# A change to a kernel

A Trainium2 kernel in Tile for eight cores. Each change is traced through the code before it is run; then its result is given, and at the end why.

## The inputs

From the reference program:

~~~python
kernel_name = 'mk_cond_resid_d2_seqx_r2_bfb44b'
_drawn_inputs = setup_float32
def setup_float32(seed: int=0):
    np.random.seed(seed)
    _w = jnp.asarray
    def _rec_inputs():
        import jax
        import jax.numpy as jnp
        _rk = jax.random.key(0)
        x = 7.22e-05 + 1 * jax.random.normal(jax.random.fold_in(_rk, 1), (16, 512, 1024), jnp.float32)
        _lenS = 512 - jax.random.randint(jax.random.fold_in(_rk, 7), (16,), 0, max(1, 512 // 4) + 1, jnp.int32)
        _lenS2 = 512 - jax.random.randint(jax.random.fold_in(_rk, 8), (16,), 0, max(1, 512 // 4) + 1, jnp.int32)
        cond_2048 = jax.random.bernoulli(jax.random.fold_in(_rk, 11), 0.5063, (16, 1024)).astype(jnp.float32)
        return (x, cond_2048)
    x, cond_2048 = _rec_inputs()
    def _L0_cond_setup():
        import jax, jax.numpy as jnp
        import numpy as np
        NH = 8
        NEG = -1e+30
        key = jax.random.key(0)
        k1, k2, k3, k4 = jax.random.split(key, 4)
        B, D, T = (4, 512, 1024)
        x = jax.random.normal(k1, (B, D, T), dtype=jnp.float32)
        mask = jax.random.randint(k2, (B, T), 0, 2).astype(jnp.float32)
        lim = float(np.sqrt(6.0 / (D + D)))
        Wq = jax.random.uniform(k3, (D, D), dtype=jnp.float32, minval=-lim, maxval=lim)
        Wo = jax.random.uniform(k4, (D, D), dtype=jnp.float32, minval=-lim, maxval=lim)
        return {'x': x, 'mask': mask, 'Wq': Wq, 'Wo': Wo}
    _L0_cond_all = _L0_cond_setup()
    _L0_cond_in = {k: v for k, v in _L0_cond_all.items() if k in ('Wq', 'Wo')}
    del _L0_cond_all
    def _L1_cond_setup():
        import jax, jax.numpy as jnp
        import numpy as np
        key = jax.random.key(0)
        k1, k2, k3 = jax.random.split(key, 3)
        B, L, D, K = (4, 2048, 1024, 4)
        x = jax.random.normal(k1, (B, L, D), dtype=jnp.float32)
        w = jax.random.normal(k2, (K, 1, D), dtype=jnp.float32) * 0.1
        b = jax.random.normal(k3, (D,), dtype=jnp.float32) * 0.1
        return {'x': x, 'w': w, 'b': b}
    _L1_cond_all = _L1_cond_setup()
    _L1_cond_in = {k: v for k, v in _L1_cond_all.items() if k in ('b',)}
    del _L1_cond_all
    return {'x': x, 'cond_2048': cond_2048, 'L0_cond_Wq': _L0_cond_in['Wq'], 'L0_cond_Wo': _L0_cond_in['Wo'], 'L1_cond_b': _L1_cond_in['b']}
def setup_float32(seed=0):
    import zlib
    import numpy as np
    out = dict(_drawn_inputs(seed))
    spreads = {}
    factors = {}
    for name, (base, spread) in spreads.items():
        noise = np.random.default_rng([zlib.crc32(name.encode()), seed]).standard_normal(out[name].shape)
        drawn = base * np.exp(spread * noise) if base else spread * noise
        out[name] = jnp.asarray(drawn.astype(out[name].dtype))
    for name, factor in factors.items():
        out[name] = (out[name] * factor).astype(out[name].dtype)
    return out
def setup_inputs():
    return {k: jnp.asarray(v).astype(jnp.bfloat16) for k, v in setup_float32(0).items()}
~~~

## The kernel

This version passes the check below. Parts that the changes do not touch are left out, as marked.

~~~python
from collections import defaultdict
from contextlib import ExitStack, nullcontext
import ml_dtypes
import numpy as np
from concourse import bass, mybir
from concourse.libnrt import CoreAddress, logical_to_physical_core_id
from concourse.replica_groups import get_dma_mask_from_physical
BF = mybir.dt.bfloat16
F32 = mybir.dt.float32
I32 = mybir.dt.uint32
ET = mybir.EngineType
ALU = mybir.AluOpType
ACTF = mybir.ActivationFunctionType
AX = mybir.AxisListType
D, T, NH, DK, K = 512, 1024, 8, 64, 16
NQ = 576
HQ = NQ // 2
WIN = 112
NW = 5
WROWS = [112, 112, 112, 112, 64]
N = 127
QLO, QHI = (0, 320), (320, 576)
QBLK = ([(0, 128), (128, 64), (192, 128)], [(320, 128), (448, 128)])
SMEAN = QLO[1] - 1
CBLK = ([0, 1, 2], [2, 3, 4])
def input_shard_spec():
    return {}
def _consts():
# ... lines 29 to 31 left out
    FT = np.zeros((128, 128))
# ... lines 33 to 41 left out
    GA = np.concatenate([al[:, None] * np.cos(a2), -al[:, None] * np.sin(a2)], 0)
    GB = np.concatenate([-al[:, None] * np.sin(a2), -al[:, None] * np.cos(a2)], 0)
# ... lines 44 to 46 left out
    CW = np.zeros((18, 128))
# ... lines 48 to 50 left out
    CV = np.zeros((18, 128))
# ... lines 52 to 61 left out
def _general(tc, nc, x, cond, Wq, Wo, bias, out):
    with ExitStack() as es:
        g1 = es.enter_context(tc.tile_pool(name="g1", bufs=1))
        g2 = es.enter_context(tc.tile_pool(name="g2", bufs=2))
        pS = es.enter_context(tc.tile_pool(name="gpS", bufs=2, space=bass.MemoryType.PSUM))
        pM = es.enter_context(tc.tile_pool(name="gpM", bufs=4, space=bass.MemoryType.PSUM))
        zd = nc.dram_tensor("zd", [15 + D, T], F32)
        idn = g1.tile([128, 128], BF, name="gid")
        nc.sync.dma_start(out=idn[:], in_=nc.inline_tensor(np.eye(128).astype(ml_dtypes.bfloat16), name="eye_g")[:, :])
        one = g1.tile([1, 128], BF, name="gone")
        nc.vector.memset(one[:], 1.0)
        zr = g1.tile([15, T], F32, name="gzr")
        nc.vector.memset(zr[:], 0.0)
        nc.sync.dma_start(out=zd[0:15, :], in_=zr[:])
        def over(dst, row):
            for c in range(2):
                p = pM.tile([128, 512], F32, name="gm", tag="gm")
                nc.tensor.matmul(p[:], lhsT=one[:], rhs=row[0:1, 512 * c:512 * c + 512], start=True, stop=True)
                nc.vector.tensor_copy(dst[:, 512 * c:512 * c + 512], p[:])
        taps = g1.tile([128, K, T], BF, name="gtaps")
        bia = g1.tile([128, T], F32, name="gbia")
        for k in range(K):
            row = g2.tile([1, T], BF, name="grow")
            nc.sync.dma_start(out=row[:], in_=cond[k:k + 1, :])
            over(taps[:, k, :], row)
        row = g2.tile([1, T], BF, name="grow")
# ... lines 88 to 90 left out
        for n, W in (("q", Wq), ("o", Wo)):
            w = g2.tile([128, 4, 512], BF, name="gw")
            nc.sync.dma_start(out=w[:], in_=W.rearrange("(o p) i -> p o i", p=128))
            wT.append(g1.tile([128, 4, 512], BF, name=f"gw{n}T"))
            for j in range(4):
                p = pM.tile([128, 512], BF, name="gm", tag="gm")
# ... lines 97 to 100 left out
        with tc.For_i(0, 16, 1) as i:
            xs = g1.tile([128, 4, T], BF, name="gx")
            nc.sync.dma_start(out=xs[:], in_=x[bass.ds(i, 1), :, :].rearrange("o (j p) t -> p (o j) t", p=128))
            row = g1.tile([1, T], BF, name="gc")
            nc.sync.dma_start(out=row[:], in_=cond[bass.ds(i, 1), :])
            rr = g1.tile([8, 128], BF, name="grr")
            nc.sync.dma_start(out=rr[:], in_=cond[bass.ds(i, 1), :].rearrange("o (k p) -> (o k) p", p=128))
            p = pM.tile([128, 8], BF, name="gm", tag="gm")
            nc.tensor.transpose(p[:], rr[:], idn[0:8, 0:8])
            rq = g1.tile([128, 8], F32, name="grq")
            nc.vector.tensor_copy(rq[:], p[:])
            c8 = g1.tile([128, T], F32, name="gc8")
            cn = g1.tile([128, T], F32, name="gcn")
# ... lines 114 to 117 left out
            qn = g1.tile([128, 8, 512], BF, name="gqn")
            qT = g1.tile([128, 4, T], BF, name="gqT")
            for t in range(8):
                p = pM.tile([128, 512], F32, name="gm", tag="gm")
# ... lines 122 to 124 left out
            for o in range(4):
                for c in range(2):
                    p = pM.tile([128, 512], F32, name="gm", tag="gm")
# ... lines 128 to 130 left out
            cx = g1.tile([128, 8, 512], BF, name="gcx")
            for h in range(NH):
                r = slice(64 * (h % 2), 64 * (h % 2) + 64)
                for t in range(8):
                    ps = pS.tile([128, 2, 512], F32, name="gs")
                    for c in range(2):
                        nc.tensor.matmul(ps[:, c, :], lhsT=qT[r, h // 2, 128 * t:128 * t + 128], rhs=qT[r, h // 2, 512 * c:512 * c + 512], start=True, stop=True)
                    lg = g2.tile([128, T], F32, name="glg")
# ... lines 139 to 141 left out
                    mx = g2.tile([128, 1], F32, name="gmx")
                    nc.vector.tensor_reduce(mx[:], lg[:], axis=AX.X, op=ALU.max)
                    nc.vector.tensor_scalar(mx[:], mx[:], -1.0, None, op0=ALU.mult)
                    e = g2.tile([128, T], BF, name="ge")
                    sm = g2.tile([128, 1], F32, name="gsm")
                    nc.scalar.activation(e[:], lg[:], ACTF.Exp, bias=mx[:], accum_out=sm[:])
                    nc.vector.reciprocal(sm[:], sm[:])
                    pt = pM.tile([128, 8, 128], BF, name="gm", tag="gm")
                    for k in range(8):
                        nc.tensor.transpose(pt[:, k, :], e[:, 128 * k:128 * k + 128], idn[:])
                    eT = g2.tile([128, 8, 128], BF, name="geT")
                    nc.vector.tensor_copy(eT[:], pt[:])
                    p = pM.tile([128, 64], F32, name="gm", tag="gm")
# ... lines 155 to 157 left out
            cT = g1.tile([128, 4, T], BF, name="gcT")
            for j in range(4):
                pt = pM.tile([128, 8, 128], BF, name="gm", tag="gm")
# ... lines 161 to 163 left out
            z = g1.tile([128, 4, T], F32, name="gz")
            for o in range(4):
                for c in range(2):
                    p = pM.tile([128, 512], F32, name="gm", tag="gm")
# ... lines 168 to 171 left out
            for o in range(4):
                nc.vector.tensor_tensor(z[:, o, :], z[:, o, :], bia[:], op=ALU.add)
                for k in range(K):
                    zk = g2.tile([128, T], F32, name="gzk")
# ... lines 176 to 178 left out
                y = g2.tile([128, T], BF, name="gy")
                nc.vector.tensor_copy(y[:], z[:, o, :])
                nc.sync.dma_start(out=out[bass.ds(i, 1), 128 * o:128 * o + 128, :].rearrange("o p t -> p (o t)"), in_=y[:])
def kernel(tc, ins, outs):
# ... lines 183 to 185 left out
    SYNC = lambda: mybir.DependencyInfo(mybir.DependencyClass.Sync, mybir.DependencyReason.DATA)
    with ExitStack() as es:
        cp = es.enter_context(tc.tile_pool(name="const", bufs=1))
        wk = es.enter_context(tc.tile_pool(name="work", bufs=2))
        sm = es.enter_context(tc.tile_pool(name="small", bufs=3))
        psS = es.enter_context(tc.tile_pool(name="psS", bufs=2, space=bass.MemoryType.PSUM))
        psA = es.enter_context(tc.tile_pool(name="psA", bufs=2, space=bass.MemoryType.PSUM))
        psF = es.enter_context(tc.tile_pool(name="psF", bufs=2, space=bass.MemoryType.PSUM))
        dr = es.enter_context(tc.tile_pool(name="dr", bufs=1, space=bass.MemoryType.DRAM))
        pid = nc.sync.partition_id()
        pida = nc.scalar.partition_id()
        NPK = 128 * 6 + 112 * 2 + 16
        wqx = cp.tile([128, 2, 4, 512], BF, name="wqx", tag="wqx")
        wq_n, wqT = wqx[:, 0], wqx[:, 1]
        pk = cp.tile([128, NPK], BF, name="pk")
        mrow = cp.tile([16, 128], BF, name="mrow")
        xsb = cp.tile([128, 2, 4, T], BF, name="xsb", tag="xsb")
        xs = [xsb[:, b] for b in range(2)]
        xw = [cp.tile([128, NW, T], BF, name=f"xw{b}") for b in range(2)]
        woc = cp.tile([128, 3584], BF, name="woc", tag="woc")
        cb, wow = woc[:, 0:T], woc[:, T:3584].rearrange("p (i c) -> p i c", c=512)
        zt = cp.tile([128, 585], BF, name="zt")
        onec = nc.inline_tensor(np.ones((1, NW * T), dtype=ml_dtypes.bfloat16), name="ones_c")
        qc = [nc.dram_tensor(f"qc{b}", [NQ, 520], BF) for b in range(2)]
        fo = [nc.dram_tensor(f"fo{b}", [NQ, 640], BF) for b in range(2)]
# ... lines 211 to 223 left out
        IDN, UT, ONE = (pk[:, 128 * i:128 * (i + 1)] for i in range(3))
        PIX = pk[:, 384:400]
        FT, CW, CV = (pk[:, 400 + 128 * i:400 + 128 * (i + 1)] for i in range(3))
        GA, GB = pk[:, 784:896], pk[:, 896:1008]
        qnb = cp.tile([128, 2, 8, 4, 130], BF, name="qnb", tag="qnb")
        qn = [qnb[:, b] for b in range(2)]
        V = [cp.tile([128, 4, 4, 130], BF, name=f"V{b}", tag=f"V{b}") for b in range(2)]
        V5 = [cp.tile([128, 2, 4, 130], BF, name=f"V5{b}", tag=f"V5{b}") for b in range(2)]
        qT = [cp.tile([128, 4, NQ], BF, name=f"qT{b}", tag=f"qT{b}") for b in range(2)]
        bd = [cp.tile([128, 4, 128], BF, name=f"bd{b}") for b in range(2)]
        kz = [cp.tile([128, 4, 2, 512], BF, name="kz")] * 2
        EB = [cp.tile([128, 2, 4, 320], BF, name=f"EB{i}") for i in range(2)]
        E5 = [cp.tile([128, 320], BF, name=f"E5{i}") for i in range(2)]
# ... lines 237 to 248 left out
        warm = psS.tile([128, 2, 512], F32, name="warm", tag="s")
        for k in range(13):
            wm = nc.tensor.matmul(warm[:, k % 2, :], lhsT=zt[:, 0:128], rhs=zt[:, 0:512], start=True, stop=True)
        with tc.high_priority():
            pmk = psA.tile([128, 16], BF, name="pmk", tag="a")
            tp = nc.tensor.transpose(pmk[:], mrow[:], IDN[0:16, 0:16])
            tc.add_manual_dep(tp.ins, wm.ins.name, mybir.DependencyInfo(mybir.DependencyClass.NoSync, mybir.DependencyReason.DATA), reason="after the warm-up")
            mz = cp.tile([128, 2, 16], BF, name="mz")
            nc.vector.memset(mz[:], 0.0)
            nc.vector.tensor_scalar(mz[:, :, 8:16], pmk[:].rearrange("p (b t) -> p b t", b=2), 1.0, None, op0=ALU.is_equal)
            pp = psA.tile([128, 2, 8], F32, name="pp", tag="a")
# ... lines 260 to 262 left out
            mb = cp.tile([128, 2, 8], BF, name="mb")
            nc.vector.tensor_copy(mb[:], mz[:, :, 8:16])
            mbf = mb[:].rearrange("p b t -> p (b t)")
            posf = cp.tile([128, 16], F32, name="posf")
            nc.vector.tensor_copy(posf[:], pp[:].rearrange("p b t -> p (b t)"))
            inv = cp.tile([128, 16], F32, name="inv")
            slt = cp.tile([128, 16], F32, name="slt")
# ... lines 270 to 273 left out
            idxS = cp.tile([128, 16], I32, name="idxS")
            nc.vector.tensor_copy(idxS[:], inv[:])
            gat = cp.tile([128, 16], F32, name="gat")
            g3, s3, f3 = (t_[:].rearrange("p (b t) -> p b t", b=2) for t_ in (gat, slt, posf))
            vio = cp.tile([128, 3, 16], F32, name="vio")
# ... lines 279 to 288 left out
            idxG = cp.tile([128, 16], I32, name="idxG")
            nc.vector.tensor_copy(idxG[:], gat[:])
        for j in range(4):
            pt = (psF if j < 2 else psS).tile([128, 512], BF, name="gpt", tag="f" if j < 2 else "s")
# ... lines 293 to 295 left out
        W2 = cp.tile([128, T], BF, name="W2")
        V2 = cp.tile([128, T], BF, name="V2")
        fwo = cp.tile([128, 4, 640], BF, name="fwo")
        ctxn = [[cp.tile([128, 3 - c, 512], BF, name=f"ctxn{c}") for c in range(2)]] * 2
        cT = [[cp.tile([128, 4, 3 - c, 128], BF, name=f"cT{c}") for c in range(2)]] * 2
        rec_all = cp.tile([128, 16, 3, 2], F32, name="rec_all")
        nc.gpsimd.memset(rec_all[:], 1.0)
        flg = cp.tile([128, 4], F32, name="flg")
        fown = cp.tile([1, 16], F32, name="fown")
        fland = cp.tile([1, 8, 16], F32, name="fland")
        nc.gpsimd.memset(fown[:], 0.0)
        nc.gpsimd.memset(fland[:], 0.0)
        fint = cp.tile([1, 1], I32, name="fint")
        xsum = cp.tile([128, 2, 4], F32, name="xsum")
        xbar = cp.tile([128, 2, 4], BF, name="xbar")
        qm = cp.tile([128, 4, 2], BF, name="qm")
        NOSYNC = mybir.DependencyInfo(mybir.DependencyClass.NoSync, mybir.DependencyReason.DATA)
        vload = [[], []]
        def late(d):
            tc.add_manual_dep(d.ins, vload[0][-1].ins.name, NOSYNC, reason="the queue serves the compacted rows first")
        def late_loads():
            nc.sync.dma_start(out=cb[0:16, :], in_=cond[:, :])
            nc.sync.dma_start(out=cb[17:18, :], in_=bias.rearrange("(o t) -> o t", o=1))
            nc.sync.dma_start(out=wow[0:112, 0:4, :], in_=Wo[0:448, :].rearrange("(i p) c -> p i c", p=112))
            nc.sync.dma_start(out=wow[0:64, 4, :], in_=Wo[448:512, :])
            nc.sync.dma_start(out=wow[112:127, 1:5, :], in_=Wo[0:448, :].rearrange("(i p) c -> p i c", p=112)[97:112])
        def late_xw(b):
            nc.vector.memset(xw[b][96:128, 0, :], 0.0)
            nc.vector.memset(xw[b][64:128, 4, :], 0.0)
            xb = x[bass.ds(pid * 2 + b, 1), :, :]
            late(nc.sync.dma_start(out=xw[b][0:112, 0:4, :], in_=xb[:, 0:448, :].rearrange("o (i p) c -> p (o i) c", p=112)))
            late(nc.sync.dma_start(out=xw[b][0:64, 4, :], in_=xb[:, 448:512, :].rearrange("o p c -> p (o c)")))
            late(nc.sync.dma_start(out=xw[b][112:127, 1:5, :], in_=xb[:, 0:448, :].rearrange("o (i p) c -> p (o i) c", p=112)[97:112]))
            late(nc.sync.dma_start(out=xw[b][127:128, :, :].rearrange("p i c -> p (i c)"), in_=onec[:, :]))
        lastev, lasts = [None], [None]
        scat = [[], []]
        def qproj(b, tiles):
            sc = scat[b]
            for tt in tiles:
                late_t = b == 1 and tt >= 4
                if b == 0 or late_t:
                    pq = psF.tile([128, 512], F32, name="pq", tag="f")[:]
                elif tt % 2 == 0:
                    pq2 = psS.tile([128, 2, 512], F32, name="pq2", tag="s")
# ... lines 340 to 356 left out
                tc.add_manual_dep(s.ins, zf[b].ins.name, SYNC(), reason="after the zero fill")
# ... lines 358 to 360 left out
            if len(sc) < 8:
                return
            for (o_, i_) in ((V[b][:].rearrange("p k h d -> p k (h d)"), qc[b][0:512, :].rearrange("(k p) c -> p k c", p=128)),
                             (V5[b][0:64, 0].rearrange("p h d -> p (h d)"), qc[b][512:576, :]),
                             (V5[b][64:128, 1].rearrange("p h d -> p (h d)"), qc[b][512:576, :])):
                ld = nc.sync.dma_start(out=o_, in_=i_)
                vload[b].append(ld)
                for s in sc:
                    tc.add_manual_dep(ld.ins, s.ins.name, SYNC(), reason="all rows scattered")
        def qtrans(b):
            for p in range(4):
                pt = psF.tile([128, 640], BF, name="pqt", tag="f")
                for k in range(4):
                    nc.tensor.transpose(pt[:, 128 * k:128 * k + 128], V[b][:, k, p, 1:129], IDN)
                nc.tensor.transpose(pt[:, 512:640], V5[b][:, 0, p, 1:129], IDN)
                nc.vector.tensor_copy(qT[b][:, p, :], pt[:, 0:NQ])
                for a in range(2):
                    r = slice(64 * a, 64 * a + 64)
                    nc.vector.tensor_copy(kz[b][r, p, a, :], qT[b][r, p, 0:512])
                    nc.vector.tensor_copy(bd[b][r, p, 64 * a:64 * a + 64], qT[b][r, p, 512:576])
                yield 300
        def xmean(b):
            junk = cp.tile([128, T], BF, name="junk", tag="ys00")
            for j in range(4):
                a_ = nc.scalar.activation(junk[:], xs[b][:, j, :], ACTF.Copy, accum_out=xsum[:, b, j:j + 1])
                if b == 0:
                    tc.add_manual_dep(a_.ins, lastev[0].ins.name, NOSYNC, reason="the projection's copies go first")
                yield
            nc.scalar.mul(xbar[:, b, :], xsum[:, b, :], 1.0 / T)
        def qmean():
            pm = psF.tile([128, 4, 2], F32, name="pm", tag="f")
            for p in range(4):
                for j in range(4):
                    nc.tensor.matmul(pm[:, p, :], lhsT=wqT[:, j, 128 * p:128 * p + 128], rhs=xbar[:, :, j], start=(j == 0), stop=(j == 3))
            nc.vector.tensor_copy(qm[:], pm[:])
        def conv_setup():
            for c in range(2):
                for (M, dst) in ((CW, W2), (CV, V2)):
                    pw = psA.tile([128, 512], F32, name="pw", tag="a")
                    nc.tensor.matmul(pw[:], lhsT=M, rhs=cb[:, 512 * c:512 * c + 512], start=True, stop=True)
                    (nc.scalar.copy if c else nc.vector.tensor_copy)(dst[:, 512 * c:512 * c + 512], pw[:])
                    yield 260
            for i in range(NW):
                pw = psA.tile([128, 4, 128], F32, name="pf", tag="a")
                for j in range(4):
                    nc.tensor.matmul(pw[:, j, :], lhsT=wow[0:127, i, 128 * j:128 * j + 128], rhs=FT[0:127, :], start=True, stop=True)
                    if j % 2:
                        yield 150
                (nc.vector.tensor_copy if i % 2 else nc.scalar.copy)(fwo[:, :, 128 * i:128 * i + 128], pw[:])
        def attn():
            def av(b, c, p, eb, e5):
                nb = len(QBLK[c])
                pa = psA.tile([128, 3, 130], F32, name="pa", tag="a")
                for qt in range(nb):
                    e0 = QBLK[c][qt][0] - QBLK[c][0][0]
                    for a in range(2):
                        o = pa[:, qt, 65 * a:65 * a + 65]
                        for kt in range(4):
                            nc.tensor.matmul(o, lhsT=eb[:, a, kt, e0:e0 + 128], rhs=V[b][:, kt, p, 65 * a:65 * a + 65], start=(kt == 0), stop=False)
                        nc.tensor.matmul(o, lhsT=e5[:, e0:e0 + 128], rhs=V5[b][:, a, p, 65 * a:65 * a + 65], start=False, stop=True)
                        yield
                rec = rec_all[:, 8 * b + 4 * c + p]
                nc.vector.reciprocal(rec[:, 0:nb, :], pa[:, 0:nb, 0:130:129])
                nc.vector.tensor_tensor(ctxn[b][c][:, :, 128 * p:128 * p + 128].rearrange("p q (h d) -> p q h d", h=2), pa[:, 0:nb, 1:129].rearrange("p q (h d) -> p q h d", h=2),
                                        rec[:, 0:nb, :].unsqueeze(3).to_broadcast([128, nb, 2, 64]), op=ALU.mult)
                yield
                yield
                pt = psA.tile([128, 3, 128], BF, name="pct", tag="a")
                for qt in range(nb):
                    nc.tensor.transpose(pt[:, qt, :], ctxn[b][c][:, qt, 128 * p:128 * p + 128], IDN)
                nc.vector.tensor_copy(cT[b][c][:, p, :, :], pt[:, 0:nb, :])
                yield
            avg, after, k, qtr1 = iter(()), None, 0, qtrans(1)
            for b in range(2):
                for c in range(2):
                    q0, q1 = (QLO, QHI)[c]
                    w = q1 - q0
                    for p in range(4):
                        eb, e5 = EB[k % 2], E5[k % 2]
                        k += 1
                        for kt in range(4):
                            with nullcontext():
                                ps = psS.tile([128, 2, 512], F32, name="ps", tag="s")
                                for a in range(2):
                                    nc.tensor.matmul(ps[:, a, 0:w], lhsT=kz[b][:, p, a, 128 * kt:128 * kt + 128], rhs=qT[b][:, p, q0:q1], start=True, stop=True)
                                nc.scalar.activation(eb[:, :, kt, 0:w], ps[:, :, 0:w], ACTF.Exp, scale=0.125)
                            if kt == 3:
                                for _ in avg:
                                    pass
                                with nullcontext():
                                    ps = psS.tile([128, 2, 512], F32, name="ps", tag="s")
                                    nc.tensor.matmul(ps[:, 0, 0:w], lhsT=bd[b][:, p, :], rhs=qT[b][:, p, q0:q1], start=True, stop=True)
                                    nc.scalar.activation(e5[:, 0:w], ps[:, 0, 0:w], ACTF.Exp, scale=0.125)
                                yield after
                                after = None
                            else:
                                for _ in range(3):
                                    next(avg, None)
                                yield
                        avg = av(b, c, p, eb, e5)
                        if (b, c) == (0, 1):
                            next(qtr1, None)
                    after = (b, c)
            for _ in avg:
                pass
            yield after
        fst, gat_a, fsl = [[], []], [[], []], [[], []]
        sel = {}
        lastg, firstg = [None], [None]
        def after(i, o):
            if o is not None:
                tc.add_manual_dep(i.ins, o.ins.name, NOSYNC, reason="the rows go first")
        def selection(c):
            g = gat[:, 8 + 4 * c:12 + 4 * c]
            eng = nc.vector if c else nc.gpsimd
            hi = cp.tile([128, 3, 4], F32, name="hi")
            after(eng.tensor_scalar(hi[:, 0, :], g, 256.0, 256.0, op0=ALU.is_ge, op1=ALU.mult), None if c else lasts[0])
            after(eng.tensor_scalar(hi[:, 1, :], g, 512.0, 256.0, op0=ALU.is_ge, op1=ALU.mult), None if c else lasts[0])
            eng.tensor_tensor(hi[:, 0, :], hi[:, 0, :], hi[:, 1, :], op=ALU.add)
            eng.tensor_tensor(hi[:, 1, :], g, hi[:, 0, :], op=ALU.subtract)
            dg = cp.tile([128, 2, 4, 128], BF, name="dg")
            for k in range(2):
                for t in range(4):
                    eng.tensor_scalar(dg[:, k, t, :], IDN, hi[:, k, t:t + 1], None, op0=ALU.mult)
            yield
            pg = psA.tile([128, 4, 128], F32, name="pg", tag="a")
            for k in range(2):
                nc.tensor.matmul(pg[:], lhsT=ONE, rhs=dg[:, k], start=(k == 0), stop=(k == 1))
            gb = cp.tile([128, 512], F32, name="gb", tag="V50")
            nc.vector.tensor_copy(gb[:], pg[:].rearrange("p t q -> p (t q)"))
            yield
            blk = [(QBLK[0] + QBLK[1])[k] for k in CBLK[c]]
            sel[c] = cp.tile([128, len(blk), 512], BF, name=f"sel{c}", tag="qT0" if c else "V0")
            off = cp.tile([128, 5], F32, name="off")
            for s_, (o, m) in enumerate(blk):
                after(nc.gpsimd.tensor_scalar(off[:, s_:s_ + 1], PIX[:, 0:1], float(o), None, op0=ALU.add), lastg[0])
                if m < 128:
                    nc.gpsimd.memset(off[m:128, s_:s_ + 1], 4096.0)
                nc.gpsimd.tensor_scalar(sel[c][:, s_, :], gb[:], off[:, s_:s_ + 1], None, op0=ALU.is_equal)
            yield
        def post_a(b, c, tail):
            for qt, (s0, m) in enumerate(QBLK[c]):
                fs = cp.tile([128, 640], BF, name=f"fs{b}{c}{qt}", tag=f"fs{c}{qt}")
                for hh in range(2):
                    pf = psA.tile([128, 320], F32, name="pfo", tag="a")
                    for j in range(4):
                        nc.tensor.matmul(pf[:], lhsT=cT[b][c][:, j, qt, :], rhs=fwo[:, j, 320 * hh:320 * hh + 320], start=(j == 0), stop=(j == 3))
                    if hh == 0:
                        nc.scalar.copy(fs[:, 320 * hh:320 * hh + 320], pf[:])
                    else:
                        nc.vector.tensor_copy(fs[:, 320 * hh:320 * hh + 320], pf[:])
                    yield 600
                fsl[b].append(fs)
                if b == 1:
                    continue
                st = nc.gpsimd.dma_start(out=fo[b][s0:s0 + m, :], in_=fs[0:m, :])
                for g in gat_a[b]:
                    tc.declare_no_dep(st.ins, g.ins, reason="the first half reads only earlier slots")
                fst[b].append(st)
        def gathers(b, c):
            fg = []
            for tt in range(4 * c, 4 * c + 4):
                lastg[0] = None
                fg.append(wk.tile([128, 640], BF, name=f"fg{tt % 4}"))
# ... lines 525 to 529 left out
                if tt == 5:
                    firstg[0] = g
                if c == 0:
                    gat_a[b].append(g)
                for st in fst[b]:
                    tc.add_manual_dep(g.ins, st.ins.name, SYNC(), reason="rows written")
            return fg
        def post_b(b, c, fg, tail):
            cs = slice(512 * c, 512 * c + 512)
            ysg = {}
            def fwd(i):
                pz = psF.tile([128, 512], F32, name="pz", tag="f")
                nc.tensor.matmul(pz[:], lhsT=FT, rhs=xw[b][:, i, cs], start=True, stop=False)
                yield 260
                if fg is None:
                    for q, k in enumerate(CBLK[c]):
                        nc.tensor.matmul(pz[:], lhsT=fsl[b][k][:, 128 * i:128 * i + 128], rhs=sel[c][:, q, :], start=False, stop=(q == 2))
                for q in range(4 if fg else 0):
                    nc.tensor.matmul(pz[:, 128 * q:128 * q + 128], lhsT=fg[q][:, 128 * i:128 * i + 128], rhs=IDN, start=False, stop=(q == 3))
                z = sm.tile([128, 512], BF, name="z")
                nc.scalar.copy(z[:], pz[:])
                m1 = sm.tile([128, 512], BF, name="m1")
                nc.vector.tensor_tensor(m1[:], z[:], W2[:, cs], op=ALU.mult)
                m2 = sm.tile([128, 512], BF, name="m2")
                nc.vector.tensor_tensor(m2[:], z[:], V2[:, cs], op=ALU.mult)
                yield 260
                return m1, m2
            def inv_(i, m1, m2):
                r, g = WROWS[i], i // 2
                py = (psA if tail else psF).tile([128, 512], F32, name="py", tag="a" if tail else "f")
                nc.tensor.matmul(py[0:112, :], lhsT=GA, rhs=m1[:], start=True, stop=False)
                yield 260
                nc.tensor.matmul(py[0:112, :], lhsT=GB, rhs=m2[:], start=False, stop=True)
                if i % 2 == 0:
                    ysg[g] = cp.tile([112, 2, 512], BF, name=f"ys{b}{c}{g}", tag=f"ys{c}{g}")
                if tail and i % 2:
                    lastys[0] = nc.scalar.copy(ysg[g][0:r, i % 2, :], py[0:r, :])
                else:
                    lastys[0] = nc.vector.tensor_copy(ysg[g][0:r, i % 2, :], py[0:r, :])
                yield 260
                src = ysg[g][0:r, i % 2, :]
                if (b, c) == (0, 0) and i >= 3:
                    exchange(b, c, i, src, recv=False)
                    held.append((b, c, i, src))
                else:
                    exchange(b, c, i, src)
            prev = None
            for i in range(NW):
                m = yield from fwd(i)
                if prev:
                    yield from inv_(*prev)
                prev = (i,) + m
            yield from inv_(*prev)
        held, lastys = [], [None]
        land = {}
        def make_landing(b, cs_):
            outs_ = []
            if 0 in cs_:
                for g, tag in enumerate(("xsb", "qnb", "wqx")):
                    t_ = cp.tile([112, 7, 2, 512] if g < 2 else [64, 7, 512], BF, name=f"lnd{b}0{g}", tag=tag)
                    outs_.append(t_[(slice(None),) * len(t_.shape)])
                    for i in range(2 * g, min(2 * g + 2, NW)):
                        land[b, 0, i] = t_[:, :, i % 2, :] if g < 2 else t_[:, :, :]
            if 1 in cs_:
                for i, tag in enumerate(("ld0", "ld1", "ld2", "ld3", "woc")):
                    t_ = cp.tile([WROWS[i], 7, 512], BF, name=f"lnd{b}1{i}", tag=tag)
                    outs_.append(t_[:, :, :])
                    land[b, 1, i] = t_[:, :, :]
            if b == 1 and 1 in cs_:
                outs_.append(fland[:])
            return tc.collective(replica_groups=[list(range(8))], shared_outs=outs_, sems=NW * len(cs_) + (cs_ == (1,)), alternate_barrier_sems=True)
        bulk = defaultdict(list)
        def exchange(b, c, i, src, send=True, recv=True):
            r0, rn, ld, sem = 112 * i, WROWS[i], land[b, c, i], cc.sems[NW * c * (1 - b) + i]
            cs = slice(512 * c, 512 * c + 512)
            for arm in tc.SwitchCoreId([ET.Pool, ET.SP], n=128):
                r = arm.logical % 8
                if r == 0 and recv:
                    me = arm.pa.phys
                    tot = 0
                    for q in range(1, 8):
                        ph = logical_to_physical_core_id(arm.logical + q, arm.node_id_4)
                        tot += bin(get_dma_mask_from_physical(ph, me)).count("1")
                    if send:
                        cc.wait_entry_barrier(synchronizes=[ld])
                    cc.wait_inc(sem, tot, acquire=[ld])
                    for q0, q1 in (((0, 4), (4, 7)) if b == 0 and rn != 64 else ((0, 7),)):
                        st = nc.sync.dma_start(out=out[2 + b + 2 * q0:1 + b + 2 * q1:2, r0:r0 + rn, cs].rearrange("q p t -> p q t"), in_=ld[:, q0:q1, :])
                        bulk[arm.logical].append(st)
                        if len(bulk[arm.logical]) > 3:
                            tc.add_manual_dep(st.ins, bulk[arm.logical][-4].ins.name, SYNC(), reason="at most three in flight")
                        if not send:
                            tc.add_manual_dep(st.ins, firstg[0].ins.name, SYNC(), reason="the gathers go first")
                    ow = nc.sync.dma_start(out=out[b, r0:r0 + rn, cs], in_=src)
                    tc.add_manual_dep(ow.ins, st.ins.name, NOSYNC, reason="the other cores' rows arrive first")
                elif r and send:
                    peer = logical_to_physical_core_id(arm.logical - r, arm.node_id_4)
                    ca = CoreAddress.from_physical(peer)
                    mask = get_dma_mask_from_physical(arm.pa.phys, peer)
                    cc.remote_dma(ld[:, r - 1, :], src, remote_sem=sem, pid=ca.pnc, routing_id=ca.rid, dma_engine_mask=mask)
        def flag():
            ok = cp.tile([128, 96], F32, name="ok")
            nc.vector.tensor_scalar(ok[:], rec_all[:].rearrange("p k q a -> p (k q a)"), 1e-30, None, op0=ALU.is_ge)
            nc.vector.tensor_reduce(flg[:, 0:1], ok[:], axis=AX.X, op=ALU.min)
            nc.vector.tensor_reduce(flg[:, 1:2], vio[:].rearrange("p k t -> p (k t)"), axis=AX.X, op=ALU.max)
            nc.vector.tensor_reduce(flg[:, 2:3], rec_all[:].rearrange("p k q a -> p (k q a)"), axis=AX.X, op=ALU.max)
            nc.vector.tensor_scalar(flg[:, 2:3], flg[:, 2:3], 1e30, None, op0=ALU.is_gt)
            nc.vector.tensor_tensor(flg[:, 1:2], flg[:, 1:2], flg[:, 2:3], op=ALU.max)
            fb = cp.tile([128, 1], BF, name="fb")
            nc.vector.scalar_tensor_tensor(fb[:], in0=flg[:, 1:2], scalar=1.0, in1=flg[:, 0:1], op0=ALU.add, op1=ALU.subtract)
            pfl = psS.tile([1, 16], F32, name="pfl", tag="s")
            nc.tensor.matmul(pfl[:, 0:1], lhsT=fb[:], rhs=ONE[:, 0:1], start=True, stop=True)
            nc.vector.tensor_copy(fown[:, 0:1], pfl[:, 0:1])
            for arm in tc.SwitchCoreId([ET.Pool, ET.SP], n=128):
                r = arm.logical % 8
                if r == 0:
                    me = arm.pa.phys
                    tot = sum(bin(get_dma_mask_from_physical(logical_to_physical_core_id(arm.logical + q, arm.node_id_4), me)).count("1") for q in range(1, 8))
                    cc.wait_entry_barrier(synchronizes=[fland[:]])
                    cc.wait_inc(cc.sems[NW], tot, acquire=[fland[:]])
                else:
                    peer = logical_to_physical_core_id(arm.logical - r, arm.node_id_4)
                    ca = CoreAddress.from_physical(peer)
                    cc.remote_dma(fland[:, r, :], fown[:], remote_sem=cc.sems[NW], pid=ca.pnc, routing_id=ca.rid,
                                  dma_engine_mask=get_dma_mask_from_physical(arm.pa.phys, peer))
        def flag_value():
            fmx = cp.tile([1, 2], F32, name="fmx")
            fr = nc.vector.tensor_reduce(fmx[:, 0:1], fland[:].rearrange("p r k -> p (r k)"), axis=AX.X, op=ALU.max)
            after(fr, lastys[0])
            nc.vector.tensor_tensor(fmx[:, 1:2], fmx[:, 0:1], fown[:, 0:1], op=ALU.add)
            nc.vector.tensor_scalar(fint[:], fmx[:, 1:2], 1.0, None, op0=ALU.min)
            return nc.values_load(fint[:], min_val=0, max_val=1)
        def drain(*gens):
            for g in gens:
                for _ in g:
                    pass
        def chain(*gens):
            for g in gens:
                yield from g
        late_loads()
        drain(qproj(0, range(8)))
# ... lines 671 to 676 left out
        fgs = {}
        def first(ph, tail):
            yield from post_a(*ph, tail)
            fgs[ph] = gathers(*ph) if ph[0] == 0 else None
        def second(ph, tail):
            yield from post_b(*ph, fgs[ph], tail)
        tasks, steps = [], 0
        sb = [selection(0), selection(1)]
        xm1 = xmean(1)
        done = []
        def work(budget):
            while budget > 0 and tasks:
                c = next(tasks[0], None)
                if c is None:
                    tasks.pop(0)
                else:
                    budget -= c
        for ev in attn():
            if ev is not None:
                done.append(ev)
                if len(done) == 1:
                    ce = es.enter_context(ExitStack())
                    cc = ce.enter_context(make_landing(0, (0, 1)))
                    late_xw(1)
                if len(done) == 3:
                    work(1e9)
                    ce.close()
                    cc = ce.enter_context(make_landing(1, (0,)))
                if len(done) == 4:
                    drain(first(ev, True))
                    work(1e9)
                    ce.close()
                    cc = ce.enter_context(make_landing(1, (1,)))
                if ev[1] == 0:
                    nc.vector.tensor_copy(cT[ev[0]][0][:, :, 2, 127:128], qm[:, :, ev[0]:ev[0] + 1])
                if len(done) < 4:
                    drain(first(ev, False))
                if len(done) == 2:
                    for h in held:
                        exchange(*h, send=False)
                steps = 0
                if len(done) == 2:
                    next(sb[0])
                tasks.append(second(ev, len(done) == 4))
            steps += 1
            if len(done) == 2 and steps == 7:
                next(sb[0])
                next(sb[1])
            if len(done) == 2 and steps in (13, 14):
                next(sb[1])
            if not done:
                if steps == 1:
                    tasks.append(qproj(1, range(4, 8)))
                if steps in (3, 5, 7, 9, 11):
                    next(xm1, None)
                if steps == 13:
                    qmean()
                    next(sb[0])
                work(550)
            elif steps > 6 or len(done) == 4:
                work(550)
        flag()
        work(1e9)
# ... lines 740 to 743 left out
~~~

## The check

Each version is built for the chip and then run in the instruction-level simulator with its race detector on. The run must end, and the outputs must be finite and agree with the reference within bounds. A version can fail by a data race, a semaphore race, a deadlock, NaN or inf, wrong values, a read of memory that it has not written, or a refusal by the build. The simulator fills memory that was never written with NaN and refuses most reads of bytes that still belong to an earlier tile. Tile gives a tile its slot at its first write; tiles of one tag take their slots in the order in which the code first writes them, while other ready work may be reordered; a deadlock over slots is found when the kernel is built.

## Change 1, to the kernel above

~~~diff
--- before.py
+++ after.py
@@ -498,7 +498,21 @@
                     nc.gpsimd.memset(off[m:128, s_:s_ + 1], 4096.0)
                 nc.gpsimd.tensor_scalar(sel[c][:, s_, :], gb[:], off[:, s_:s_ + 1], None, op0=ALU.is_equal)
             yield
+        def post_cols(c, c0, c1):
+            for qt in range(len(QBLK[c])):
+                pf = psA.tile([128, 512], F32, name="pfo", tag="a")
+                for j in range(4):
+                    nc.tensor.matmul(pf[:, 0:c1 - c0], lhsT=cT[1][c][:, j, qt, :], rhs=fwo[:, j, c0:c1], start=(j == 0), stop=(j == 3))
+                    if j == 1 and c1 - c0 > 256:
+                        yield 450
+                (nc.vector.tensor_copy if qt % 2 else nc.scalar.copy)(fsl[1][3 * c + qt][:, c0:c1], pf[:, 0:c1 - c0])
+                yield 450 if c1 - c0 > 256 else 250
         def post_a(b, c, tail):
+            if b == 1:
+                for qt in range(len(QBLK[c])):
+                    fsl[b].append(cp.tile([128, 640], BF, name=f"fs{b}{c}{qt}", tag=f"fs{c}{qt}"))
+                yield from post_cols(c, 0, 128)
+                return
             for qt, (s0, m) in enumerate(QBLK[c]):
                 fs = cp.tile([128, 640], BF, name=f"fs{b}{c}{qt}", tag=f"fs{c}{qt}")
                 for hh in range(2):
@@ -511,8 +525,6 @@
                         nc.vector.tensor_copy(fs[:, 320 * hh:320 * hh + 320], pf[:])
                     yield 600
                 fsl[b].append(fs)
-                if b == 1:
-                    continue
                 st = nc.gpsimd.dma_start(out=fo[b][s0:s0 + m, :], in_=fs[0:m, :])
                 for g in gat_a[b]:
                     tc.declare_no_dep(st.ins, g.ins, reason="the first half reads only earlier slots")
@@ -553,6 +565,8 @@
                 m2 = sm.tile([128, 512], BF, name="m2")
                 nc.vector.tensor_tensor(m2[:], z[:], V2[:, cs], op=ALU.mult)
                 yield 260
+                if b == 1 and i == 0:
+                    yield from post_cols(c, 128, 640)
                 return m1, m2
             def inv_(i, m1, m2):
                 r, g = WROWS[i], i // 2
@@ -562,7 +576,7 @@
                 nc.tensor.matmul(py[0:112, :], lhsT=GB, rhs=m2[:], start=False, stop=True)
                 if i % 2 == 0:
                     ysg[g] = cp.tile([112, 2, 512], BF, name=f"ys{b}{c}{g}", tag=f"ys{c}{g}")
-                if tail and i % 2:
+                if tail and i % 2 == 0:
                     lastys[0] = nc.scalar.copy(ysg[g][0:r, i % 2, :], py[0:r, :])
                 else:
                     lastys[0] = nc.vector.tensor_copy(ysg[g][0:r, i % 2, :], py[0:r, :])
@@ -582,26 +596,48 @@
             yield from inv_(*prev)
         held, lastys = [], [None]
         land = {}
-        def make_landing(b, cs_):
+        cc, ce, cc_first = None, None, [0]
+        NSPLIT = 2
+        def make_landing(b, ws):
             outs_ = []
-            if 0 in cs_:
-                for g, tag in enumerate(("xsb", "qnb", "wqx")):
-                    t_ = cp.tile([112, 7, 2, 512] if g < 2 else [64, 7, 512], BF, name=f"lnd{b}0{g}", tag=tag)
-                    outs_.append(t_[(slice(None),) * len(t_.shape)])
-                    for i in range(2 * g, min(2 * g + 2, NW)):
-                        land[b, 0, i] = t_[:, :, i % 2, :] if g < 2 else t_[:, :, :]
-            if 1 in cs_:
-                for i, tag in enumerate(("ld0", "ld1", "ld2", "ld3", "woc")):
-                    t_ = cp.tile([WROWS[i], 7, 512], BF, name=f"lnd{b}1{i}", tag=tag)
+            for w in ws:
+                c, i = w // NW, w % NW
+                if c:
+                    t_ = cp.tile([WROWS[i], 7, 512], BF, name=f"lnd{b}1{i}", tag=("ld0", "ld1", "ld2", "ld3", "woc")[i])
                     outs_.append(t_[:, :, :])
                     land[b, 1, i] = t_[:, :, :]
-            if b == 1 and 1 in cs_:
+                elif i % 2 == 0:
+                    g = i // 2
+                    t_ = cp.tile([112, 7, 2, 512] if g < 2 else [64, 7, 512], BF, name=f"lnd{b}0{g}", tag=("xsb", "qnb", "wqx")[g])
+                    outs_.append(t_[(slice(None),) * len(t_.shape)])
+                    for k in range(i, min(i + 2, NW)):
+                        land[b, 0, k] = t_[:, :, k % 2, :] if g < 2 else t_[:, :, :]
+            flagged = b == 1 and ws[-1] == 2 * NW - 1
+            if flagged:
                 outs_.append(fland[:])
-            return tc.collective(replica_groups=[list(range(8))], shared_outs=outs_, sems=NW * len(cs_) + (cs_ == (1,)), alternate_barrier_sems=True)
+            cc_first[0] = ws[0]
+            return tc.collective(replica_groups=[list(range(8))], shared_outs=outs_, sems=len(ws) + flagged, alternate_barrier_sems=True)
         bulk = defaultdict(list)
+        late_own = []
         def exchange(b, c, i, src, send=True, recv=True):
-            r0, rn, ld, sem = 112 * i, WROWS[i], land[b, c, i], cc.sems[NW * c * (1 - b) + i]
+            nonlocal cc
+            if (b, c, i) == (1, 0, NSPLIT):
+                ce.close()
+                cc = ce.enter_context(make_landing(1, range(NSPLIT, 2 * NW)))
+            r0, rn, ld, sem = 112 * i, WROWS[i], land[b, c, i], cc.sems[NW * c + i - cc_first[0]]
             cs = slice(512 * c, 512 * c + 512)
+            own_first = (b, c) == (1, 1)
+            def receive(i, sem, tot, logical):
+                r0, rn, ld = 112 * i, WROWS[i], land[b, c, i]
+                cc.wait_inc(sem, tot, acquire=[ld])
+                for q0, q1 in (((0, 4), (4, 7)) if b == 0 and rn != 64 else ((0, 7),)):
+                    st = nc.sync.dma_start(out=out[2 + b + 2 * q0:1 + b + 2 * q1:2, r0:r0 + rn, cs].rearrange("q p t -> p q t"), in_=ld[:, q0:q1, :])
+                    bulk[logical].append(st)
+                    if len(bulk[logical]) > 3:
+                        tc.add_manual_dep(st.ins, bulk[logical][-4].ins.name, SYNC(), reason="at most three in flight")
+                    if not send:
+                        tc.add_manual_dep(st.ins, firstg[0].ins.name, SYNC(), reason="the gathers go first")
+                return st
             for arm in tc.SwitchCoreId([ET.Pool, ET.SP], n=128):
                 r = arm.logical % 8
                 if r == 0 and recv:
@@ -612,16 +648,15 @@
                         tot += bin(get_dma_mask_from_physical(ph, me)).count("1")
                     if send:
                         cc.wait_entry_barrier(synchronizes=[ld])
-                    cc.wait_inc(sem, tot, acquire=[ld])
-                    for q0, q1 in (((0, 4), (4, 7)) if b == 0 and rn != 64 else ((0, 7),)):
-                        st = nc.sync.dma_start(out=out[2 + b + 2 * q0:1 + b + 2 * q1:2, r0:r0 + rn, cs].rearrange("q p t -> p q t"), in_=ld[:, q0:q1, :])
-                        bulk[arm.logical].append(st)
-                        if len(bulk[arm.logical]) > 3:
-                            tc.add_manual_dep(st.ins, bulk[arm.logical][-4].ins.name, SYNC(), reason="at most three in flight")
-                        if not send:
-                            tc.add_manual_dep(st.ins, firstg[0].ins.name, SYNC(), reason="the gathers go first")
-                    ow = nc.sync.dma_start(out=out[b, r0:r0 + rn, cs], in_=src)
-                    tc.add_manual_dep(ow.ins, st.ins.name, NOSYNC, reason="the other cores' rows arrive first")
+                    if own_first:
+                        nc.sync.dma_start(out=out[b, r0:r0 + rn, cs], in_=src)
+                        late_own.append((i, sem))
+                        for w in ([late_own[-3]] if i > 1 else []) + (late_own[-2:] if i == NW - 1 else []):
+                            receive(*w, tot, arm.logical)
+                    else:
+                        st = receive(i, sem, tot, arm.logical)
+                        ow = nc.sync.dma_start(out=out[b, r0:r0 + rn, cs], in_=src)
+                        tc.add_manual_dep(ow.ins, st.ins.name, NOSYNC, reason="the other cores' rows arrive first")
                 elif r and send:
                     peer = logical_to_physical_core_id(arm.logical - r, arm.node_id_4)
                     ca = CoreAddress.from_physical(peer)
@@ -646,11 +681,11 @@
                     me = arm.pa.phys
                     tot = sum(bin(get_dma_mask_from_physical(logical_to_physical_core_id(arm.logical + q, arm.node_id_4), me)).count("1") for q in range(1, 8))
                     cc.wait_entry_barrier(synchronizes=[fland[:]])
-                    cc.wait_inc(cc.sems[NW], tot, acquire=[fland[:]])
+                    cc.wait_inc(cc.sems[-1], tot, acquire=[fland[:]])
                 else:
                     peer = logical_to_physical_core_id(arm.logical - r, arm.node_id_4)
                     ca = CoreAddress.from_physical(peer)
-                    cc.remote_dma(fland[:, r, :], fown[:], remote_sem=cc.sems[NW], pid=ca.pnc, routing_id=ca.rid,
+                    cc.remote_dma(fland[:, r, :], fown[:], remote_sem=cc.sems[-1], pid=ca.pnc, routing_id=ca.rid,
                                   dma_engine_mask=get_dma_mask_from_physical(arm.pa.phys, peer))
         def flag_value():
             fmx = cp.tile([1, 2], F32, name="fmx")
@@ -696,17 +731,15 @@
                 done.append(ev)
                 if len(done) == 1:
                     ce = es.enter_context(ExitStack())
-                    cc = ce.enter_context(make_landing(0, (0, 1)))
+                    cc = ce.enter_context(make_landing(0, range(2 * NW)))
                     late_xw(1)
                 if len(done) == 3:
                     work(1e9)
                     ce.close()
-                    cc = ce.enter_context(make_landing(1, (0,)))
+                    cc = ce.enter_context(make_landing(1, range(NSPLIT)))
                 if len(done) == 4:
                     drain(first(ev, True))
                     work(1e9)
-                    ce.close()
-                    cc = ce.enter_context(make_landing(1, (1,)))
                 if ev[1] == 0:
                     nc.vector.tensor_copy(cT[ev[0]][0][:, :, 2, 127:128], qm[:, :, ev[0]:ev[0] + 1])
                 if len(done) < 4:
@@ -733,7 +766,7 @@
                     qmean()
                     next(sb[0])
                 work(550)
-            elif steps > 6 or len(done) == 4:
+            elif steps > (1 if len(done) == 3 else 6) or len(done) == 4:
                 work(550)
         flag()
         work(1e9)
~~~

### Trace

**Step 1. The diff, hunk by hunk.**
1. `post_cols(c, c0, c1)` is new. It uses `pf` [128,512] F32 in psA tag "a", `cT[1][c]`, `fwo[:, j, c0:c1]` and `fsl[1][3 * c + qt]`. For b == 1, `post_a` now allocates the fs tiles and writes columns 0:128 only.
2. The `if b == 1: continue` goes from `post_a`.
3. `fwd` runs `post_cols(c, 128, 640)` at its end when b == 1 and i == 0.
4. `inv_`: with tail, the scalar copy moves from odd i to even i.
5. `make_landing(b, ws)` takes window numbers. The semaphores number `len(ws) + flagged`, and `cc_first` holds the first window.
6. `exchange`: the collective is replaced at (1,0,2), the semaphore index changes, and `receive` and the list `late_own` are new. For (1,1) the core's own store goes first and the receives are delayed.
7. `flag` uses `cc.sems[-1]`.
8. The main loop makes landings for windows 0..9, then 0..1, and the third inside `exchange`. Work in the third phase starts at steps > 1.

**Step 2. Are the fs columns written before they are read?**
`post_a(1,0)` appends three tiles (indices 0, 1, 2) and `post_a(1,1)` two (3, 4). `3 * c + qt` gives 0..2 and 3..4, which agrees.
`fwd(0)` reads `fsl[b][k][:, 0:128]`, written by `post_cols(c, 0, 128)` in the drained `first`. `fwd(1)` reads 128:256, written by `post_cols(c, 128, 640)` before `fwd(0)` returns. `fwd(4)` reads 512:640, inside the same span.
For c = 1, `CBLK[1]` begins with k = 2, a c = 0 tile. All its columns are written by the end of `post_b(1,0)`, which `work(1e9)` at done == 4 ends before `post_b(1,1)` is queued.
The later reads of `cT[1][0]` meet no new writer: attn in that phase writes `cT[1][1]`, a separate tile. Closed.

**Step 3. Can psA, two slots, lock up through `post_cols`?**
`pf` is 512 × 4 = 2048 bytes, one bank, and the matmul has N = 512, the limit the Trainium skill gives for one bank. ScalarE and VectorE may both read PSUM.
The yield at j == 1 leaves a `pf` open. With budget 550, `fwd(0)` spends 260 + 260, so 30 remains and the next step stops at that yield.
`pa` may be open as well, which makes two slots. The next attn steps can finish `pa` and then allocate `pct`. The next `pa` comes only after the kt == 3 yield, and the `work` in between finishes `pf`.
For b = 1, c = 0 the `py` tiles are in psF. For c = 1 attn has ended, and the open tiles are closed one after another. No cycle appears.

**Step 4. Semaphores and landing tiles.**
b = 0: `cc_first` = 0, so (c,i) uses 5c + i, 0..9 of 10.
Second landing, windows 0..1: w = 0 makes the xsb tile with `land[1,0,0]` and `land[1,0,1]`; two semaphores, indices 0 and 1.
At (1,0,2) the old context closes and windows 2..9 open: w = 2 makes qnb (i = 2, 3), w = 4 makes wqx, w = 5..9 make ld0..ld3 and woc. There are 8 + 1 = 9 semaphores. (1,0,2) gives 2 − 2 = 0, (1,0,4) gives 2, (1,1,0) gives 3, (1,1,4) gives 7, and the flag at −1 is 8. All are distinct.
All b = 0 exchanges were queued before, by `work(1e9)` at done == 3. `nonlocal cc` binds the variable that the main loop assigns. Both receives into the xsb tile stand in the code before the close. The indices hold.

**Step 5. The delayed receives. Does each window get exactly one receive?**
For (1,1) the lines are `late_own.append((i, sem))` and `for w in ([late_own[-3]] if i > 1 else []) + (late_own[-2:] if i == NW - 1 else [])`.
With one append per call the list would be 0, 1, 2, 3, 4: i = 2 receives 0, i = 3 receives 1, i = 4 receives 2, then 3 and 4. That is the evident plan.
The append, however, stands inside `for arm in tc.SwitchCoreId([ET.Pool, ET.SP], n=128)`, under `r == 0` with `r = arm.logical % 8`. How many arms enter it?
With n = 128 the logical numbers 0, 8, ..., 120 all have r == 0, which is 16 arms. The code treats arms as several: `bulk[logical]` is keyed by the arm so that one arm's stores do not mix with another's. `late_own` has no such key.

**Step 6. The list by hand, arms in ascending order.**
After i = 0 it holds 16 entries for window 0, and after i = 1 also 16 for window 1.
i = 2, arm 0: after the append the tail is 1, 1, 2, so `[-3]` is window 1. Window 1 is received and window 0 is not.
i = 3, arm 0: tail 2, 2, 3, so window 2 is received.
i = 4, arm 0: tail 3, 3, 4. `[-3]` is window 3 and `[-2:]` is windows 3 and 4.
Arm 0 therefore receives 1, 2, 3, 3, 4.
Arm 8 at i = 4 has tail 3, 4, 4 and receives 3, 4, 4, after 1 and 2.
Arm 16 and later have tail 4, 4, 4 at i = 4 and receive 4 three times, after 2 and 3.
Every r == 0 arm misses window 0 and waits more than once on some semaphore.

**Step 7. What does a second `wait_inc` on one semaphore do?**
The senders run `cc.remote_dma(ld[:, r - 1, :], src, remote_sem=sem, ...)` once per window and peer, so each window's semaphore receives `tot` increments in all.
Arm 0 calls `cc.wait_inc(sem, tot, acquire=[ld])` twice for window 3, semaphore index 6. If the wait consumes increments, or asks for a further `tot` as its name says, the second has no source and SP (or Pool) waits for ever.
If it is a plain threshold at `tot`, it passes, and window 3 is merely stored twice.

**Step 8. What happens without a hang?**
Window 0 of (1,1) is rows 0:112, columns 512:1024. Its rows for the other seven cores (batches 3, 5, ..., 15) reach `out` only through `receive(0, ...)`, which no arm issues. Those output bytes are never written on this path and would remain NaN. The own-row stores do not cover them.
Window 0's semaphore would also be incremented with no wait on it before the collective ends.

**Step 9. The remaining places.**
Hunk 4 swaps an engine on PSUM copies that both engines may do: i = 0, 2, 4 go to ScalarE, the rest to VectorE, into distinct halves of `ysg`.
The flag's `cc.sems[-1]` is the third collective's extra semaphore, since the third context is still open then. `fland` is among its shared outputs through `flagged`.
The removed lines at done == 4 (`ce.close()` and a new landing) are taken over by `exchange` at (1,0,2). These close.

**Step 10. Weighing.**
The fs columns, the PSUM slots and the semaphore indices hold. The fault is `late_own`, shared by 16 arms but indexed as if one arm filled it. It does not depend on schedule.
The receiving core should wait a second time for window 3's increments, which come only once, before the kernel can end, so a hang is expected first. The lesser alternative is the unwritten window 0 surfacing as NaN in the output.

Verdict before the run: it deadlocks (chance of passing: 8 in 100).

### Result

The version deadlocked.

~~~text
concourse.bass_interp.DeadlockException: Deadlock detected!
 Core 0 deadlocked waiting for Sem96 (barrier_Pool_Activation_PE_DVE_SP_gather), sem=3 is_ge 4 in instruction I-29978
 Core 0 deadlocked waiting for Sem97 (barrier_Pool_Activation_PE_DVE_SP_release), sem=0 is_ge 1 in instruction I-29972
~~~

## Trying a fix

Steps 5 to 7 found this fault in `late_own`. Window 3's doubled announcement never fills on core 0, so one engine misses the barrier: Sem96 stays at 3 of 4 and the waiter on Sem97 at 0 of 1. Each arm needs its own list, as `bulk` has.

~~~diff
--- before.py
+++ after.py
@@ -619,5 +619,5 @@
             return tc.collective(replica_groups=[list(range(8))], shared_outs=outs_, sems=len(ws) + flagged, alternate_barrier_sems=True)
         bulk = defaultdict(list)
-        late_own = []
+        late_own = defaultdict(list)
         def exchange(b, c, i, src, send=True, recv=True):
             nonlocal cc
@@ -651,6 +651,7 @@
                     if own_first:
                         nc.sync.dma_start(out=out[b, r0:r0 + rn, cs], in_=src)
-                        late_own.append((i, sem))
-                        for w in ([late_own[-3]] if i > 1 else []) + (late_own[-2:] if i == NW - 1 else []):
+                        own = late_own[arm.logical]
+                        own.append((i, sem))
+                        for w in ([own[-3]] if i > 1 else []) + (own[-2:] if i == NW - 1 else []):
                             receive(*w, tot, arm.logical)
                     else:
~~~

Each receiving arm now appends once per call, so it receives windows 0, 1, 2 at i = 2, 3, 4 and then 3 and 4. Every semaphore is announced once with `tot`, and every landing tile is stored once. No tile or semaphore is added. The remaining risk is a second fault behind the hang, in the collective replaced inside `exchange` or in the delayed receives; the indices of step 4 make that the less likely outcome. Chance of passing: 82 in 100.

The patched version passed the check.

The run confirms that a list per arm ends the deadlock, and it bears out the fs columns, PSUM slots and indices of steps 2 to 4 in the simulator; it was not run on a chip. The patch cures the fault and gives up no part of the change. The forecast's "every landing tile is stored once" holds for the delayed windows of (1,1), which have one tile and one store each, but not for every tile: for `b == 0` a window with `rn != 64` goes out in two stores, and `land[1, 0, 0]` and `land[1, 0, 1]` share one tile.

## Why change 1 failed

The deciding rule is the tools' settled behaviour: `cc.wait_inc`, as called here, executes nothing and announces `tot` further increments. Later accesses of `acquire=[ld]` wait for the announced count, and so does the kernel's end. The senders supply `tot` once per window.

Before the change each arm announced its own window in the same `exchange` call, with no list shared between arms. A chip would wait for the same missing increments (not run).

The trace in hindsight. Steps 5 and 6 decided it, and their sequences recount correctly. Step 7 rested on a guess about the wait. Its "asks for a further `tot`" is right, but the wait is not in the call: `wait_inc` as called here executes nothing and raises the announced count, for which SP's second store of window 3 from `ld` and the kernel's end wait. Its other branch, "a plain threshold at `tot`, it passes", is settled as wrong. Step 8's unreceived window 0 is real but did not surface, since the deadlock came first; in the patched version each receiving arm receives window 0.

To carry over. When receives are delayed through a Python list filled inside a loop over core arms, run the list by hand over several arms and check that what each receiving arm announces on a semaphore adds up to the increments that its senders supply, and that no window is left without a receive.
